# Pairwise bilinear interaction scores between feature embeddings, batch by batch

A Trainium2 kernel in raw Bass, and a series of changes to it. Each change is traced through the code, then its result is given.

The kernel handles the 2048 batch rows in 32 blocks of 64, alternating between two halves of `x` and two copies of `ft` and `bl`. The sync engine loads 20 chunks of ten features per block into a four-slot ring, the tensor engine transposes each chunk into `ft_psum`, and the vector engine copies it to `ft`. The tensor engine multiplies `ft` by the weights, the scalar engine copies the products to `bl`, and two further matmuls per row give the scores. Vector and scalar engines copy alternate pairs of rows into four `staging` slots, from which sync stores partitions 0 to 95 and gpsimd stores 96 to 99. While block n is scored, block n + 1 is transposed and multiplied, and counting semaphores order every hand-over between engines.

## The reference

~~~python
import numpy as np
import jax
import jax.numpy as jnp
def _softmax(x, axis=-1):
    return jax.nn.softmax(x, axis=axis)
def _gelu(x):
    return jax.nn.gelu(x, approximate=True)
def _silu(x):
    return jax.nn.silu(x)
def _sigmoid(x):
    return jax.nn.sigmoid(x)
def _layernorm(x, axis=-1, eps=1e-05):
    m = jnp.mean(x, axis=axis, keepdims=True)
    v = jnp.var(x, axis=axis, keepdims=True)
    return (x - m) / jnp.sqrt(v + eps)
def _scatter_add(tgt, idx, src, axis=0):
    return tgt.at[idx].add(src)
def _segment_sum(src, seg, n):
    return jax.ops.segment_sum(src, seg, n)
kernel_name = 'mk_rec_standalone_d1_rec_r8_f1486a'
def setup_inputs(seed: int=0):
    np.random.seed(seed)
    _w = jnp.asarray
    def _rec_inputs():
        import jax
        import jax.numpy as jnp
        _rk = jax.random.key(seed)
        r_feature = -0.0002422 + 0.999987 * jax.random.normal(jax.random.fold_in(_rk, 1), (2048, 200, 64), jnp.float32)
        return r_feature
    r_feature = _rec_inputs()
    def _L0_rec_setup():
        import jax, jax.numpy as jnp
        import numpy as np
        B, F, E = (256, 200, 64)
        key = jax.random.key(seed)
        k1, k2 = jax.random.split(key)
        feature = jax.random.normal(k1, (B, F, E), dtype=jnp.float32)
        weight = 0.01 * jax.random.normal(k2, (F, E, E), dtype=jnp.float32)
        return {'feature': feature, 'weight': weight}
    _L0_rec_all = _L0_rec_setup()
    _L0_rec_in = {k: v for k, v in _L0_rec_all.items() if k in ('weight',)}
    del _L0_rec_all
    return {'r_feature': r_feature, 'L0_rec_weight': _L0_rec_in['weight']}
def reference(r_feature, L0_rec_weight):
    import jax
    import jax.numpy as jnp
    def _L0_rec_ref(feature, weight):
        import jax, jax.numpy as jnp
        import numpy as np
        B, F, E = (256, 200, 64)
        bilinear = jnp.einsum('bie,ied->bid', feature, weight)
        out = jnp.einsum('bid,bjd->bij', bilinear, feature)
        return out
    y = _L0_rec_ref(r_feature, L0_rec_weight)
    return y
_drawn_inputs = setup_inputs
def setup_inputs(seed=0):
    import zlib
    import numpy as np
    out = dict(_drawn_inputs(seed))
    spreads = {}
    factors = {}
    for name, (base, spread) in spreads.items():
        noise = np.random.default_rng([zlib.crc32(name.encode()), seed]).standard_normal(out[name].shape)
        drawn = base * np.exp(spread * noise) if base else spread * noise
        out[name] = jnp.asarray(drawn.astype(out[name].dtype))
    for name, factor in factors.items():
        out[name] = (out[name] * factor).astype(out[name].dtype)
    return out
~~~

## The kernel

This version passes the check below.

~~~python
from contextlib import ExitStack
import concourse.bass as bass
from concourse import mybir
from concourse.alu_op_type import AluOpType as ALU
F32 = mybir.dt.float32
def feature_interaction(nc, feature, weight, out):
    B, F, E = feature.shape
    NB = 64
    BLOCKS = B // NB
    FH = F // 2
    CF = 10
    CH = CF // 2
    CHUNKS = F // CF
    XSLOTS = 4
    PB = 2
    PAIRS = NB // PB
    GB = 2 * PB
    GROUPS = NB // GB
    OSLOTS = 4
    FA = FH // 16 * 16
    BANK = 512
    WPARTS = 4
    WF = FH // WPARTS
    assert E == 64 and CHUNKS % XSLOTS == 0 and GROUPS % OSLOTS == 0 and BLOCKS % 2 == 0
    assert WF % CH == 0 and (CH + 1) * NB <= BANK and PB * F <= BANK
    feature_v = feature.rearrange("b f e -> b (f e)")
    weight_v = weight.rearrange("(m h) e d -> h e m d", h=2)
    out_v = out.rearrange("b (m h) j -> m b (h j)", h=2)
    ctx = ExitStack()
    with ctx:
        def sbuf(name, shape):
            return ctx.enter_context(nc.sbuf_tensor(name, shape, F32))
        def psum(name, shape):
            return ctx.enter_context(nc.psum_tensor(name, shape, F32))
        def sem(name):
            return ctx.enter_context(nc.semaphore(name))
        w = sbuf("w", [128, FH + 1, E])
        ident = sbuf("ident", [128, NB])
        x = sbuf("x", [128, XSLOTS * CF + 2, E])
        ft = [sbuf(f"ft{q}", [128, NB, F + 1]) for q in range(2)]
        bl = [sbuf(f"bl{q}", [128, NB, FH]) for q in range(2)]
        staging = sbuf("staging", [FH, OSLOTS, GB, 2, F])
        ft_psum = psum("ft_psum", [128, 2, BANK])
        bl_psum = psum("bl_psum", [128, 2, BANK])
        out_psum = [psum(f"out_psum{q}", [128, 2, BANK]) for q in range(2)]
        w_loaded = [sem(f"w_loaded{i}") for i in range(WPARTS)]
        x_loaded = [sem(f"x_loaded{i}") for i in range(XSLOTS)]
        ends_zeroed = sem("ends_zeroed")
        ident_zero = sem("ident_zero")
        ident_ready = sem("ident_ready")
        transposed = sem("transposed")
        ft_stored = sem("ft_stored")
        bilinear_done = sem("bilinear_done")
        bl_stored = sem("bl_stored")
        scores_done = sem("scores_done")
        staged_even = sem("staged_even")
        staged_odd = sem("staged_odd")
        out_written = [sem(f"out_written{i}") for i in range(OSLOTS)]
        rest_written = [sem(f"rest_written{i}") for i in range(OSLOTS)]
        block = ctx.enter_context(nc.Block())
        def transposes_after(s):
            return [k for k in range(CHUNKS) if 3 * k // 2 == s]
        def bilinear_after(s):
            return [k for k in range(CHUNKS) if 3 * k // 2 + 1 == s]
        def ring_place(k):
            return 1 + CF * (k % XSLOTS)
        def steps(engine, step, last_looped=BLOCKS - 2):
            step(0, 0)
            with engine.Fori(1, last_looped, 2) as n:
                step(n, 1)
                step(n + 1, 0)
            for n in range(last_looped + 1, BLOCKS - 1):
                step(n, n % 2)
        def wait_count(engine, semaphore, count):
            if not (isinstance(count, int) and count == 0):
                engine.wait_ge(semaphore, count)
        @block.sync
        def _(sp):
            def load_x(n, q, k):
                if not isinstance(n, int) or n > 0 or k >= XSLOTS:
                    sp.wait_ge(transposed, n * CHUNKS + k - XSLOTS + (2 if k >= XSLOTS else 1))
                before = 1 if k % XSLOTS == 0 and k > 0 else 0
                sp.dma_start(x[64 * q:64 * q + NB, ring_place(k) - before:ring_place(k) + CF, :],
                             feature_v[bass.ds(n * NB, NB), E * (CF * k - before):E * CF * (k + 1)]
                             ).then_inc(x_loaded[k % XSLOTS], 16)
            def store(n, g):
                sp.wait_ge(staged_even, n * GROUPS + g + 1)
                sp.wait_ge(staged_odd, n * GROUPS + g + 1)
                sp.dma_start(out_v[0:FA, bass.ds(n * NB + GB * g, GB), :], staging[0:FA, g % OSLOTS]
                             ).then_inc(out_written[g % OSLOTS], 16)
            AHEAD = XSLOTS - 1
            def step(n, q):
                for s in range(PAIRS):
                    for k in transposes_after(s):
                        if k + AHEAD < CHUNKS:
                            load_x(n + 1, 1 - q, k + AHEAD)
                        elif not (isinstance(n, int) and n == BLOCKS - 2):
                            load_x(n + 2, q, k + AHEAD - CHUNKS)
                    if s % 2 == 1 and s >= 3:
                        store(n, (s - 3) // 2)
                store(n, GROUPS - 1)
            load_x(0, 0, 0)
            for part in range(WPARTS):
                for h in range(2):
                    sp.dma_start(w[64 * h:64 * h + 64, WF * part + h:WF * (part + 1) + h, :],
                                 weight_v[h, :, WF * part:WF * (part + 1), :]
                                 ).then_inc(w_loaded[part], 16)
                load_x(0, 0, part + 1)
            for k in range(WPARTS + 1, CHUNKS):
                load_x(0, 0, k)
            for k in range(AHEAD):
                load_x(1, 1, k)
            steps(sp, step, BLOCKS - 4)
            for g in range(GROUPS):
                store(BLOCKS - 1, g)
            for slot in range(OSLOTS):
                sp.wait_ge(out_written[slot], 16 * BLOCKS * GROUPS // OSLOTS)
                sp.wait_ge(rest_written[slot], 16 * BLOCKS * GROUPS // OSLOTS)
        @block.gpsimd
        def _(pool):
            nc.gpsimd.memset(ident[:], 0.0).then_inc(ident_zero, 1)
            for h in range(2):
                pool.wait_ge(ident_zero, h + 1)
                nc.gpsimd.affine_select(out=ident[:], in_=ident[:], compare_op=ALU.not_equal, fill=1.0,
                                        base=-64 * h, pattern=[[-1, NB]], channel_multiplier=1
                                        ).then_inc(ident_ready if h else ident_zero, 1)
            def store_rest(n, g):
                pool.wait_ge(staged_even, n * GROUPS + g + 1)
                pool.wait_ge(staged_odd, n * GROUPS + g + 1)
                pool.dma_start(out_v[FA:FH, bass.ds(n * NB + GB * g, GB), :], staging[FA:FH, g % OSLOTS]
                               ).then_inc(rest_written[g % OSLOTS], 16)
            with pool.Fori(0, BLOCKS) as n:
                for g in range(GROUPS):
                    store_rest(n, g)
        @block.tensor
        def _(pe):
            def transposes(n, q, k):
                pe.wait_ge(x_loaded[k % XSLOTS], 16 * (n * (CHUNKS // XSLOTS) + k // XSLOTS + 1))
                wait_count(pe, ft_stored, n * CHUNKS + k)
                pe.nop(nofuse=True)
                pe.wait_ge(ident_ready, 1)
                for c in range(CF + (k == CHUNKS - 1)):
                    place = ring_place(k) + c - 1
                    bank, col = min(c // CH, 1), c - CH * min(c // CH, 1)
                    last = nc.tensor.transpose(ft_psum[:, bank, NB * col:NB * (col + 1)],
                                               x[64 * q:64 * q + NB, place:place + 2, :],
                                               ident[64 * q:64 * q + NB, :])
                last.then_inc(transposed, 1)
            def bilinear(n, q, k):
                pe.wait_ge(ft_stored, n * CHUNKS + k + 1)
                wait_count(pe, bl_stored, n * CHUNKS + k)
                if isinstance(n, int) and n == 0 and CH * k % WF == 0:
                    pe.wait_ge(w_loaded[CH * k // WF], 32)
                for c in range(CH):
                    m = CH * k + c
                    for h in range(2):
                        last = nc.tensor.matmul(bl_psum[:, h, NB * c:NB * (c + 1)],
                                                w[64 * h:64 * h + 64, m:m + 2, :],
                                                ft[q][64 * h:64 * h + 64, :, 2 * m + 1],
                                                start=True, stop=True)
                last.then_inc(bilinear_done, 1)
            def scores(n, q, s):
                if s == 0:
                    pe.wait_ge(bl_stored, n * CHUNKS + CHUNKS)
                wait_count(pe, staged_odd if s % 2 else staged_even, n * (PAIRS // 2) + s // 2)
                for b in range(PB):
                    for h in range(2):
                        last = nc.tensor.matmul(out_psum[s % 2][0:FH, h, F * b:F * (b + 1)],
                                                bl[q][64 * h:64 * h + 64, PB * s + b, :],
                                                ft[q][64 * h:64 * h + 64, PB * s + b, 1 - h:1 - h + F],
                                                start=True, stop=True)
                last.then_inc(scores_done, 1)
            def step(n, q):
                for s in range(PAIRS):
                    scores(n, q, s)
                    for k in transposes_after(s):
                        transposes(n + 1, 1 - q, k)
                    for k in bilinear_after(s):
                        bilinear(n + 1, 1 - q, k)
            pe.wait_ge(ends_zeroed, 1)
            transposes(0, 0, 0)
            for k in range(1, CHUNKS):
                transposes(0, 0, k)
                bilinear(0, 0, k - 1)
            bilinear(0, 0, CHUNKS - 1)
            steps(pe, step)
            for s in range(PAIRS):
                scores(BLOCKS - 1, 1, s)
        def stage_pair(engine, copy, staged, n, s):
            g = s // 2
            engine.wait_ge(scores_done, n * PAIRS + s + 1)
            uses = n * (GROUPS // OSLOTS) + g // OSLOTS
            wait_count(engine, out_written[g % OSLOTS], 16 * uses)
            wait_count(engine, rest_written[g % OSLOTS], 16 * uses)
            b = PB * (s % 2)
            copy(staging[:, g % OSLOTS, b:b + PB, :, :].rearrange("p b h j -> p h b j"),
                 out_psum[s % 2][0:FH, :, 0:PB * F].rearrange("p h (b j) -> p h b j", j=F)
                 ).then_inc(staged, 1)
        @block.vector
        def _(dve):
            def store_ft(n, q, k):
                dve.wait_ge(transposed, n * CHUNKS + k + 1)
                if k == CHUNKS - 1:
                    nc.vector.tensor_copy(ft[q][:, :, F], ft_psum[:, 1, CH * NB:(CH + 1) * NB])
                nc.vector.tensor_copy(
                    ft[q][:, :, CF * k:CF * (k + 1)].rearrange("p b (g c) -> p g b c", g=2),
                    ft_psum[:, :, 0:CH * NB].rearrange("p g (c b) -> p g b c", b=NB)
                    ).then_inc(ft_stored, 1)
            def step(n, q):
                for s in range(PAIRS):
                    if s % 2 == 0:
                        stage_pair(dve, nc.vector.tensor_copy, staged_even, n, s)
                    for k in transposes_after(s):
                        store_ft(n + 1, 1 - q, k)
            nc.vector.memset(x[:, 0, :], 0.0)
            nc.vector.memset(x[:, XSLOTS * CF + 1, :], 0.0)
            nc.vector.memset(w[0:64, FH, :], 0.0)
            nc.vector.memset(w[64:128, 0, :], 0.0).then_inc(ends_zeroed, 1)
            for k in range(CHUNKS):
                store_ft(0, 0, k)
            steps(dve, step)
            for s in range(0, PAIRS, 2):
                stage_pair(dve, nc.vector.tensor_copy, staged_even, BLOCKS - 1, s)
        @block.scalar
        def _(act):
            def store_bl(n, q, k):
                act.wait_ge(bilinear_done, n * CHUNKS + k + 1)
                for h in range(2):
                    last = nc.scalar.copy(bl[q][64 * h:64 * h + 64, :, CH * k:CH * (k + 1)],
                                          bl_psum[64 * h:64 * h + 64, h, 0:CH * NB].rearrange(
                                              "p (c b) -> p b c", b=NB))
                last.then_inc(bl_stored, 1)
            def step(n, q):
                for s in range(PAIRS):
                    if s % 2 == 1:
                        stage_pair(act, nc.scalar.copy, staged_odd, n, s)
                    for k in bilinear_after(s):
                        store_bl(n + 1, 1 - q, k)
            for k in range(CHUNKS):
                store_bl(0, 0, k)
            steps(act, step)
            for s in range(1, PAIRS, 2):
                stage_pair(act, nc.scalar.copy, staged_odd, BLOCKS - 1, s)
def kernel(r_feature, L0_rec_weight):
    import numpy as np
    import concourse.bacc as bacc
    from concourse.bass_utils import run_bass_kernel_spmd
    nc = bacc.Bacc("TRN2", target_bir_lowering=False, num_devices=1, dynamic_dma_scratch_size=4096)
    feature = np.ascontiguousarray(r_feature)
    weight = np.ascontiguousarray(L0_rec_weight)
    B, F, _ = feature.shape
    feature_dram = nc.dram_tensor("feature_dram", feature.shape, F32, kind="ExternalInput").ap()
    weight_dram = nc.dram_tensor("weight_dram", weight.shape, F32, kind="ExternalInput").ap()
    out_dram = nc.dram_tensor("out_dram", (B, F, F), F32, kind="ExternalOutput").ap()
    feature_interaction(nc, feature_dram, weight_dram, out_dram)
    done = run_bass_kernel_spmd(nc, [{"feature_dram": feature, "weight_dram": weight}], core_ids=[0])
    return done.results[0]["out_dram"]
~~~

## The check

Each version is built for the chip and then run in the instruction-level simulator with its race detector on. The run must end, and the outputs must be finite and agree with the reference within bounds. A version can fail by a data race (a PSUM bank conflict among them), a semaphore race, a deadlock, NaN or inf, wrong values, a read of memory that it has not written, or a refusal by the build. The simulator fills memory that was never written with NaN and refuses most reads of bytes that still belong to an earlier tile.

## Change 1, to the kernel above

~~~diff
--- before.py
+++ after.py
@@ -56,7 +56,6 @@
         staged_even = sem("staged_even")
         staged_odd = sem("staged_odd")
         out_written = [sem(f"out_written{i}") for i in range(OSLOTS)]
-        rest_written = [sem(f"rest_written{i}") for i in range(OSLOTS)]
         block = ctx.enter_context(nc.Block())
         def transposes_after(s):
             return [k for k in range(CHUNKS) if 3 * k // 2 == s]
@@ -64,21 +63,18 @@
             return [k for k in range(CHUNKS) if 3 * k // 2 + 1 == s]
         def ring_place(k):
             return 1 + CF * (k % XSLOTS)
-        def steps(engine, step, last_looped=BLOCKS - 2):
-            step(0, 0)
-            with engine.Fori(1, last_looped, 2) as n:
-                step(n, 1)
-                step(n + 1, 0)
-            for n in range(last_looped + 1, BLOCKS - 1):
-                step(n, n % 2)
-        def wait_count(engine, semaphore, count):
-            if not (isinstance(count, int) and count == 0):
-                engine.wait_ge(semaphore, count)
+        def steps(engine, step):
+            with engine.Fori(0, BLOCKS // 2 - 1) as it:
+                step(2 * it, 0)
+                step(2 * it + 1, 1)
+            step(BLOCKS - 2, 0)
         @block.sync
         def _(sp):
             def load_x(n, q, k):
-                if not isinstance(n, int) or n > 0 or k >= XSLOTS:
-                    sp.wait_ge(transposed, n * CHUNKS + k - XSLOTS + (2 if k >= XSLOTS else 1))
+                if k >= XSLOTS:
+                    sp.wait_ge(transposed, n * CHUNKS + k - XSLOTS + 2)
+                elif not isinstance(n, int):
+                    sp.wait_ge(transposed, (n - 1) * CHUNKS)
                 before = 1 if k % XSLOTS == 0 and k > 0 else 0
                 sp.dma_start(x[64 * q:64 * q + NB, ring_place(k) - before:ring_place(k) + CF, :],
                              feature_v[bass.ds(n * NB, NB), E * (CF * k - before):E * CF * (k + 1)]
@@ -110,14 +106,17 @@
                 load_x(0, 0, k)
             for k in range(AHEAD):
                 load_x(1, 1, k)
-            steps(sp, step, BLOCKS - 4)
+            steps(sp, step)
             for g in range(GROUPS):
                 store(BLOCKS - 1, g)
             for slot in range(OSLOTS):
-                sp.wait_ge(out_written[slot], 16 * BLOCKS * GROUPS // OSLOTS)
-                sp.wait_ge(rest_written[slot], 16 * BLOCKS * GROUPS // OSLOTS)
+                sp.wait_ge(out_written[slot], 32 * BLOCKS * GROUPS // OSLOTS)
         @block.gpsimd
         def _(pool):
+            nc.gpsimd.memset(x[:, 0, :], 0.0)
+            nc.gpsimd.memset(x[:, XSLOTS * CF + 1, :], 0.0)
+            nc.gpsimd.memset(w[0:64, FH, :], 0.0)
+            nc.gpsimd.memset(w[64:128, 0, :], 0.0).then_inc(ends_zeroed, 1)
             nc.gpsimd.memset(ident[:], 0.0).then_inc(ident_zero, 1)
             for h in range(2):
                 pool.wait_ge(ident_zero, h + 1)
@@ -128,7 +127,7 @@
                 pool.wait_ge(staged_even, n * GROUPS + g + 1)
                 pool.wait_ge(staged_odd, n * GROUPS + g + 1)
                 pool.dma_start(out_v[FA:FH, bass.ds(n * NB + GB * g, GB), :], staging[FA:FH, g % OSLOTS]
-                               ).then_inc(rest_written[g % OSLOTS], 16)
+                               ).then_inc(out_written[g % OSLOTS], 16)
             with pool.Fori(0, BLOCKS) as n:
                 for g in range(GROUPS):
                     store_rest(n, g)
@@ -136,8 +135,7 @@
         def _(pe):
             def transposes(n, q, k):
                 pe.wait_ge(x_loaded[k % XSLOTS], 16 * (n * (CHUNKS // XSLOTS) + k // XSLOTS + 1))
-                wait_count(pe, ft_stored, n * CHUNKS + k)
-                pe.nop(nofuse=True)
+                pe.wait_ge(ft_stored, n * CHUNKS + k)
                 pe.wait_ge(ident_ready, 1)
                 for c in range(CF + (k == CHUNKS - 1)):
                     place = ring_place(k) + c - 1
@@ -148,7 +146,7 @@
                 last.then_inc(transposed, 1)
             def bilinear(n, q, k):
                 pe.wait_ge(ft_stored, n * CHUNKS + k + 1)
-                wait_count(pe, bl_stored, n * CHUNKS + k)
+                pe.wait_ge(bl_stored, n * CHUNKS + k)
                 if isinstance(n, int) and n == 0 and CH * k % WF == 0:
                     pe.wait_ge(w_loaded[CH * k // WF], 32)
                 for c in range(CH):
@@ -162,7 +160,7 @@
             def scores(n, q, s):
                 if s == 0:
                     pe.wait_ge(bl_stored, n * CHUNKS + CHUNKS)
-                wait_count(pe, staged_odd if s % 2 else staged_even, n * (PAIRS // 2) + s // 2)
+                pe.wait_ge(staged_odd if s % 2 else staged_even, n * (PAIRS // 2) + s // 2)
                 for b in range(PB):
                     for h in range(2):
                         last = nc.tensor.matmul(out_psum[s % 2][0:FH, h, F * b:F * (b + 1)],
@@ -189,9 +187,7 @@
         def stage_pair(engine, copy, staged, n, s):
             g = s // 2
             engine.wait_ge(scores_done, n * PAIRS + s + 1)
-            uses = n * (GROUPS // OSLOTS) + g // OSLOTS
-            wait_count(engine, out_written[g % OSLOTS], 16 * uses)
-            wait_count(engine, rest_written[g % OSLOTS], 16 * uses)
+            engine.wait_ge(out_written[g % OSLOTS], 32 * (n * (GROUPS // OSLOTS) + g // OSLOTS))
             b = PB * (s % 2)
             copy(staging[:, g % OSLOTS, b:b + PB, :, :].rearrange("p b h j -> p h b j"),
                  out_psum[s % 2][0:FH, :, 0:PB * F].rearrange("p h (b j) -> p h b j", j=F)
@@ -212,10 +208,6 @@
                         stage_pair(dve, nc.vector.tensor_copy, staged_even, n, s)
                     for k in transposes_after(s):
                         store_ft(n + 1, 1 - q, k)
-            nc.vector.memset(x[:, 0, :], 0.0)
-            nc.vector.memset(x[:, XSLOTS * CF + 1, :], 0.0)
-            nc.vector.memset(w[0:64, FH, :], 0.0)
-            nc.vector.memset(w[64:128, 0, :], 0.0).then_inc(ends_zeroed, 1)
             for k in range(CHUNKS):
                 store_ft(0, 0, k)
             steps(dve, step)
~~~

The change merges rest_written into out_written with doubled counts, starts the step loop at block 0, rewrites the waits in load_x, moves the four end memsets to gpsimd and drops the nop in transposes. Two things are to be checked: whether each x_loaded semaphore has only one load in flight when transposes waits on it, and whether ends_zeroed reaches 1 only after all four memsets have landed.

`transposes(0, 0, 17)` waits for `x_loaded[1]` at 16 * 5 = 80, the loads of chunks 1, 5, 9, 13 and 17. In the prologue `load_x(0, 0, 19)` waits for 17 transposes, chunks 0 to 16. `load_x(1, 1, 1)` then takes neither branch, because k is below `XSLOTS` and n is an integer. It adds 16 to the same semaphore with chunk 17's load possibly in flight. That is a fault, but it lies 17 transposes into the run.

No transpose starts before `pe.wait_ge(ends_zeroed, 1)`, so the gpsimd memsets come earlier, and no wait stands between them. `x[:, XSLOTS * CF + 1, :]` covers 128 partitions, of which core 4 writes 64 to 79. `w[64:128, 0, :]` starts at partition 64, and core k serves an instruction's own partitions 16k to 16k + 15, so core 0 writes 64 to 79.

The Trainium skill's GPSIMD page says that consecutive Pool instructions are no barrier between Q7 cores. Core 0 can therefore write into those 16 partitions while core 4 is still writing there, and the two writes are unordered.

Verdict: it fails with a data race.

Result: the version failed with a data race.

~~~text
RaceCondition: Serialization hazard (Pool instruction with Q7 core 4 writing SBUF partitions 64-79 then Pool instruction with Q7 core 0 writing SBUF partitions 64-79): the earlier instruction is Pool instruction #6 and engine Pool is only synchronized with Pool instructions through #4 when the current instruction issues; two Q7 cores both reading, or both writing, the same 16 SBUF partitions at the same time can corrupt data and hang the Pool engine (seen on trn2 hardware). Make the Pool engine wait for the earlier instruction's completion before it issues the current one.
Earlier instruction:
I-922 :  PL Memset out=[dt.float32@x_set+2624:[[2688, 128], [1, 64]]] mode=Const constant=0 
Current instruction:
I-924 :  PL Memset out=[dt.float32@w_set+413696:[[6464, 64], [1, 64]]] mode=Const constant=0  update:S[ends_zeroed]++1
~~~

## Change 2, to the kernel above

~~~diff
--- before.py
+++ after.py
@@ -190,8 +190,8 @@
             g = s // 2
             engine.wait_ge(scores_done, n * PAIRS + s + 1)
             uses = n * (GROUPS // OSLOTS) + g // OSLOTS
-            wait_count(engine, out_written[g % OSLOTS], 16 * uses)
-            wait_count(engine, rest_written[g % OSLOTS], 16 * uses)
+            engine.wait_ge(out_written[g % OSLOTS], 16 * uses)
+            engine.wait_ge(rest_written[g % OSLOTS], 16 * uses)
             b = PB * (s % 2)
             copy(staging[:, g % OSLOTS, b:b + PB, :, :].rearrange("p b h j -> p h b j"),
                  out_psum[s % 2][0:FH, :, 0:PB * F].rearrange("p h (b j) -> p h b j", j=F)
~~~

In stage_pair the change replaces the two wait_count calls on out_written and rest_written with direct wait_ge calls, so that a count of zero also becomes a wait. Two things are to be checked: whether a wait_ge with the constant count zero builds and is satisfied at once, and whether the waits still keep each staging slot from being overwritten before both of its stores have read it.

`uses` is n * 4 + g // 4. It is the integer 0 only in `step(0, 0)` for g = 0 to 3. That makes eight `stage_pair` calls, s = 0, 2, 4, 6 on the vector engine and 1, 3, 5, 7 on the scalar engine, with two zero waits each. `wait_count` already passed every other count to `wait_ge`, so these 16 waits are all that is new. Zero is an ordinary threshold, and a semaphore that counts up from 0 meets it at once. The first increments come from stores that wait for `staged_even` and `staged_odd`, hence after these waits.

Each slot is used four times per block. `store` reads partitions 0 to 95 and adds 16 to `out_written`; `store_rest` reads 96 to 99 and adds 16 to `rest_written`. Both wait for the even and odd copies of their own group, so the stores of use u follow the copies of use u. When those copies wait for 16 * u, only u earlier stores have been issued on each semaphore. Reaching 16 * u therefore means that all of them have finished, and no slot is overwritten early.

Verdict: it passes the check.

Result: the version passed the check.

## Change 3, to the kernel above

~~~diff
--- before.py
+++ after.py
@@ -56,7 +56,6 @@
         staged_even = sem("staged_even")
         staged_odd = sem("staged_odd")
         out_written = [sem(f"out_written{i}") for i in range(OSLOTS)]
-        rest_written = [sem(f"rest_written{i}") for i in range(OSLOTS)]
         block = ctx.enter_context(nc.Block())
         def transposes_after(s):
             return [k for k in range(CHUNKS) if 3 * k // 2 == s]
@@ -64,21 +63,18 @@
             return [k for k in range(CHUNKS) if 3 * k // 2 + 1 == s]
         def ring_place(k):
             return 1 + CF * (k % XSLOTS)
-        def steps(engine, step, last_looped=BLOCKS - 2):
-            step(0, 0)
-            with engine.Fori(1, last_looped, 2) as n:
-                step(n, 1)
-                step(n + 1, 0)
-            for n in range(last_looped + 1, BLOCKS - 1):
-                step(n, n % 2)
-        def wait_count(engine, semaphore, count):
-            if not (isinstance(count, int) and count == 0):
-                engine.wait_ge(semaphore, count)
+        def steps(engine, step):
+            with engine.Fori(0, BLOCKS // 2 - 1) as it:
+                step(2 * it, 0)
+                step(2 * it + 1, 1)
+            step(BLOCKS - 2, 0)
         @block.sync
         def _(sp):
             def load_x(n, q, k):
-                if not isinstance(n, int) or n > 0 or k >= XSLOTS:
-                    sp.wait_ge(transposed, n * CHUNKS + k - XSLOTS + (2 if k >= XSLOTS else 1))
+                if k >= XSLOTS:
+                    sp.wait_ge(transposed, n * CHUNKS + k - XSLOTS + 2)
+                elif not isinstance(n, int):
+                    sp.wait_ge(transposed, (n - 1) * CHUNKS)
                 before = 1 if k % XSLOTS == 0 and k > 0 else 0
                 sp.dma_start(x[64 * q:64 * q + NB, ring_place(k) - before:ring_place(k) + CF, :],
                              feature_v[bass.ds(n * NB, NB), E * (CF * k - before):E * CF * (k + 1)]
@@ -110,12 +106,11 @@
                 load_x(0, 0, k)
             for k in range(AHEAD):
                 load_x(1, 1, k)
-            steps(sp, step, BLOCKS - 4)
+            steps(sp, step)
             for g in range(GROUPS):
                 store(BLOCKS - 1, g)
             for slot in range(OSLOTS):
-                sp.wait_ge(out_written[slot], 16 * BLOCKS * GROUPS // OSLOTS)
-                sp.wait_ge(rest_written[slot], 16 * BLOCKS * GROUPS // OSLOTS)
+                sp.wait_ge(out_written[slot], 32 * BLOCKS * GROUPS // OSLOTS)
         @block.gpsimd
         def _(pool):
             nc.gpsimd.memset(ident[:], 0.0).then_inc(ident_zero, 1)
@@ -128,7 +123,7 @@
                 pool.wait_ge(staged_even, n * GROUPS + g + 1)
                 pool.wait_ge(staged_odd, n * GROUPS + g + 1)
                 pool.dma_start(out_v[FA:FH, bass.ds(n * NB + GB * g, GB), :], staging[FA:FH, g % OSLOTS]
-                               ).then_inc(rest_written[g % OSLOTS], 16)
+                               ).then_inc(out_written[g % OSLOTS], 16)
             with pool.Fori(0, BLOCKS) as n:
                 for g in range(GROUPS):
                     store_rest(n, g)
@@ -136,7 +131,7 @@
         def _(pe):
             def transposes(n, q, k):
                 pe.wait_ge(x_loaded[k % XSLOTS], 16 * (n * (CHUNKS // XSLOTS) + k // XSLOTS + 1))
-                wait_count(pe, ft_stored, n * CHUNKS + k)
+                pe.wait_ge(ft_stored, n * CHUNKS + k)
                 pe.nop(nofuse=True)
                 pe.wait_ge(ident_ready, 1)
                 for c in range(CF + (k == CHUNKS - 1)):
@@ -148,7 +143,7 @@
                 last.then_inc(transposed, 1)
             def bilinear(n, q, k):
                 pe.wait_ge(ft_stored, n * CHUNKS + k + 1)
-                wait_count(pe, bl_stored, n * CHUNKS + k)
+                pe.wait_ge(bl_stored, n * CHUNKS + k)
                 if isinstance(n, int) and n == 0 and CH * k % WF == 0:
                     pe.wait_ge(w_loaded[CH * k // WF], 32)
                 for c in range(CH):
@@ -162,7 +157,7 @@
             def scores(n, q, s):
                 if s == 0:
                     pe.wait_ge(bl_stored, n * CHUNKS + CHUNKS)
-                wait_count(pe, staged_odd if s % 2 else staged_even, n * (PAIRS // 2) + s // 2)
+                pe.wait_ge(staged_odd if s % 2 else staged_even, n * (PAIRS // 2) + s // 2)
                 for b in range(PB):
                     for h in range(2):
                         last = nc.tensor.matmul(out_psum[s % 2][0:FH, h, F * b:F * (b + 1)],
@@ -189,9 +184,7 @@
         def stage_pair(engine, copy, staged, n, s):
             g = s // 2
             engine.wait_ge(scores_done, n * PAIRS + s + 1)
-            uses = n * (GROUPS // OSLOTS) + g // OSLOTS
-            wait_count(engine, out_written[g % OSLOTS], 16 * uses)
-            wait_count(engine, rest_written[g % OSLOTS], 16 * uses)
+            engine.wait_ge(out_written[g % OSLOTS], 32 * (n * (GROUPS // OSLOTS) + g // OSLOTS))
             b = PB * (s % 2)
             copy(staging[:, g % OSLOTS, b:b + PB, :, :].rearrange("p b h j -> p h b j"),
                  out_psum[s % 2][0:FH, :, 0:PB * F].rearrange("p h (b j) -> p h b j", j=F)
~~~

The change merges rest_written into out_written with doubled counts, starts the step loop at block 0, replaces wait_count by wait_ge and rewrites the waits in load_x. Two things are to be checked: whether the out_written counts in stage_pair prove that both stores of a staging slot have finished, and whether each x_loaded semaphore has only one load in flight when transposes waits on it.

Use u of a staging slot has `stage_pair` wait for `out_written` at 32 * u. Each earlier use adds 16 from `store` and 16 from `store_rest`. Both stores of use u wait for `staged_even` and `staged_odd`, which follow both copies and hence both waits for 32 * u. Only 2 * u stores can then have been issued on the slot, so 32 * u is reached only when every one has finished. As arithmetic, the merged count holds.

`transposes(0, 0, 17)` waits for `x_loaded[1]` at 16 * (0 + 4 + 1) = 80, the loads of chunks 1, 5, 9, 13 and 17 of block 0. On sync, `load_x(0, 0, 19)` waits for 17 transposes, which end with chunk 16. `load_x(1, 1, 1)` follows with k below `XSLOTS` and an integer n, so it meets neither `wait_ge`. It raises `x_loaded[1]` from 80 to 96 with nothing to place it after the wait for 80.

By the Trainium skill's DMA page, two DMAs in flight on one semaphore can mix their engine increments. The count of 80 may include part of block 1's load while part of chunk 17 is missing.

Verdict: it fails with a semaphore race.

Result: the version failed with a semaphore race.

~~~text
SemaphoreRace: SP (I-97) increments semaphore 105:x_loaded1 from 80 to 96 and is not ordered after PE (I-1586)'s wait for it >= 80, which can be met by SP (I-91) (incremented it to 80) and also by this update: on hardware the wait may pass after either.
~~~

## Change 4, on top of change 2

~~~diff
--- before.py
+++ after.py
@@ -64,16 +64,11 @@
             return [k for k in range(CHUNKS) if 3 * k // 2 + 1 == s]
         def ring_place(k):
             return 1 + CF * (k % XSLOTS)
-        def steps(engine, step, last_looped=BLOCKS - 2):
-            step(0, 0)
-            with engine.Fori(1, last_looped, 2) as n:
-                step(n, 1)
-                step(n + 1, 0)
-            for n in range(last_looped + 1, BLOCKS - 1):
-                step(n, n % 2)
-        def wait_count(engine, semaphore, count):
-            if not (isinstance(count, int) and count == 0):
-                engine.wait_ge(semaphore, count)
+        def steps(engine, step):
+            with engine.Fori(0, BLOCKS // 2 - 1) as it:
+                step(2 * it, 0)
+                step(2 * it + 1, 1)
+            step(BLOCKS - 2, 0)
         @block.sync
         def _(sp):
             def load_x(n, q, k):
@@ -110,7 +105,7 @@
                 load_x(0, 0, k)
             for k in range(AHEAD):
                 load_x(1, 1, k)
-            steps(sp, step, BLOCKS - 4)
+            steps(sp, step)
             for g in range(GROUPS):
                 store(BLOCKS - 1, g)
             for slot in range(OSLOTS):
@@ -136,7 +131,7 @@
         def _(pe):
             def transposes(n, q, k):
                 pe.wait_ge(x_loaded[k % XSLOTS], 16 * (n * (CHUNKS // XSLOTS) + k // XSLOTS + 1))
-                wait_count(pe, ft_stored, n * CHUNKS + k)
+                pe.wait_ge(ft_stored, n * CHUNKS + k)
                 pe.nop(nofuse=True)
                 pe.wait_ge(ident_ready, 1)
                 for c in range(CF + (k == CHUNKS - 1)):
@@ -148,7 +143,7 @@
                 last.then_inc(transposed, 1)
             def bilinear(n, q, k):
                 pe.wait_ge(ft_stored, n * CHUNKS + k + 1)
-                wait_count(pe, bl_stored, n * CHUNKS + k)
+                pe.wait_ge(bl_stored, n * CHUNKS + k)
                 if isinstance(n, int) and n == 0 and CH * k % WF == 0:
                     pe.wait_ge(w_loaded[CH * k // WF], 32)
                 for c in range(CH):
@@ -162,7 +157,7 @@
             def scores(n, q, s):
                 if s == 0:
                     pe.wait_ge(bl_stored, n * CHUNKS + CHUNKS)
-                wait_count(pe, staged_odd if s % 2 else staged_even, n * (PAIRS // 2) + s // 2)
+                pe.wait_ge(staged_odd if s % 2 else staged_even, n * (PAIRS // 2) + s // 2)
                 for b in range(PB):
                     for h in range(2):
                         last = nc.tensor.matmul(out_psum[s % 2][0:FH, h, F * b:F * (b + 1)],
@@ -200,22 +195,15 @@
         def _(dve):
             def store_ft(n, q, k):
                 dve.wait_ge(transposed, n * CHUNKS + k + 1)
-                if k == CHUNKS - 1:
-                    nc.vector.tensor_copy(ft[q][:, :, F], ft_psum[:, 1, CH * NB:(CH + 1) * NB])
-                nc.vector.tensor_copy(
-                    ft[q][:, :, CF * k:CF * (k + 1)].rearrange("p b (g c) -> p g b c", g=2),
-                    ft_psum[:, :, 0:CH * NB].rearrange("p g (c b) -> p g b c", b=NB)
-                    ).then_inc(ft_stored, 1)
+                nc.vector.tensor_copy(ft[q][:, :, CF * k:CF * (k + 1)],
+                                      ft_psum[k % 2][:, 0:CF * NB].rearrange("p (m b) -> p b m", b=NB)
+                                      ).then_inc(ft_stored, 1)
             def step(n, q):
                 for s in range(PAIRS):
                     if s % 2 == 0:
                         stage_pair(dve, nc.vector.tensor_copy, staged_even, n, s)
                     for k in transposes_after(s):
                         store_ft(n + 1, 1 - q, k)
-            nc.vector.memset(x[:, 0, :], 0.0)
-            nc.vector.memset(x[:, XSLOTS * CF + 1, :], 0.0)
-            nc.vector.memset(w[0:64, FH, :], 0.0)
-            nc.vector.memset(w[64:128, 0, :], 0.0).then_inc(ends_zeroed, 1)
             for k in range(CHUNKS):
                 store_ft(0, 0, k)
             steps(dve, step)
@@ -225,11 +213,10 @@
         def _(act):
             def store_bl(n, q, k):
                 act.wait_ge(bilinear_done, n * CHUNKS + k + 1)
-                for h in range(2):
-                    last = nc.scalar.copy(bl[q][64 * h:64 * h + 64, :, CH * k:CH * (k + 1)],
-                                          bl_psum[64 * h:64 * h + 64, h, 0:CH * NB].rearrange(
-                                              "p (c b) -> p b c", b=NB))
-                last.then_inc(bl_stored, 1)
+                to = bl[q][:, :, :].rearrange("p b (h m) -> p h b m", h=2)
+                nc.scalar.copy(to[:, :, :, CF * k:CF * (k + 1)],
+                               bl_psum[:, :, 0:CF * NB].rearrange("p h (m b) -> p h b m", b=NB)
+                               ).then_inc(bl_stored, 1)
             def step(n, q):
                 for s in range(PAIRS):
                     if s % 2 == 1:
@@ -245,7 +232,7 @@
     import numpy as np
     import concourse.bacc as bacc
     from concourse.bass_utils import run_bass_kernel_spmd
-    nc = bacc.Bacc("TRN2", target_bir_lowering=False, num_devices=1, dynamic_dma_scratch_size=4096)
+    nc = bacc.Bacc("TRN2", target_bir_lowering=False, num_devices=1)
     feature = np.ascontiguousarray(r_feature)
     weight = np.ascontiguousarray(L0_rec_weight)
     B, F, _ = feature.shape
~~~

The change starts the step loop at block 0, rewrites the copies in store_ft and store_bl, removes the four vector memsets with their ends_zeroed increment, and leaves the DMA scratch size at its default. Two things are to be checked: whether every slice in those copies lies within ft_psum, bl_psum, ft and bl as laid out, and whether all SBUF tensors fit beside the default scratch.

`bl[q]` is [128, 64, 100], so its m axis after the split has 50 places, while `CF * k:CF * (k + 1)` reaches 190:200. `0:CF * NB` asks for 640 columns of a 512-column bank. `ft_psum[k % 2]` picks a partition and not a bank, and no line increments `ends_zeroed`, for which the tensor engine waits. These faults lie in the engine bodies, which come after `nc.Block()` is entered. The `sbuf` calls stand before it.

Per partition, `w` takes 101 * 64 * 4 = 25856 bytes, `ident` 256 and `x` 42 * 64 * 4 = 10752. The two `ft` take 102912 and the two `bl` 51200. That is 190976 bytes before `staging`, which needs 4 * 4 * 2 * 200 * 4 = 25600, for 216576 in all.

The Trainium skill's SBUF page gives 224 KiB per partition on trn2, less 16 KiB of DMA descriptor scratch. The 208 KiB that remain are 212992 bytes, and the argument that held the scratch to 4096 is gone. No more than 22016 bytes are left for the 25600 of `staging`, so its allocation fails first.

Verdict: the build refuses it.

Result: the version was refused by the build.

~~~text
AssertionError: ran out of SBUF while allocating tensor staging (dt.float32[100, 4, 4, 2, 200]); need 25600B, have 21856B (base=207488, top=229344)
  line 242, in kernel: feature_interaction(nc, feature_dram, weight_dram, out_dram)
  line 42, in feature_interaction: staging = sbuf("staging", [FH, OSLOTS, GB, 2, F])
  line 32, in sbuf: return ctx.enter_context(nc.sbuf_tensor(name, shape, F32))
~~~

## Change 5, to the kernel above

~~~diff
--- before.py
+++ after.py
@@ -136,9 +136,7 @@
         def _(pe):
             def transposes(n, q, k):
                 pe.wait_ge(x_loaded[k % XSLOTS], 16 * (n * (CHUNKS // XSLOTS) + k // XSLOTS + 1))
-                wait_count(pe, ft_stored, n * CHUNKS + k)
-                pe.nop(nofuse=True)
-                pe.wait_ge(ident_ready, 1)
+                pe.wait_ge(ft_stored, n * CHUNKS + k)
                 for c in range(CF + (k == CHUNKS - 1)):
                     place = ring_place(k) + c - 1
                     bank, col = min(c // CH, 1), c - CH * min(c // CH, 1)
@@ -148,7 +146,7 @@
                 last.then_inc(transposed, 1)
             def bilinear(n, q, k):
                 pe.wait_ge(ft_stored, n * CHUNKS + k + 1)
-                wait_count(pe, bl_stored, n * CHUNKS + k)
+                pe.wait_ge(bl_stored, n * CHUNKS + k)
                 if isinstance(n, int) and n == 0 and CH * k % WF == 0:
                     pe.wait_ge(w_loaded[CH * k // WF], 32)
                 for c in range(CH):
~~~

In transposes the change drops the nop and the ident_ready wait, and there and in bilinear it replaces wait_count by wait_ge. Two things are to be checked: whether the x_loaded and ft_stored waits alone still hold back every read of x and every overwrite of ft_psum, and whether ident is fully written by gpsimd before the first transpose reads it.

`transposes` waits for `x_loaded[k % XSLOTS]` at 16 * (n * 5 + k // 4 + 1), the full count of every load into that slot up to chunk k. It then waits for `ft_stored` at n * 20 + k, so the vector engine has copied every earlier chunk out of `ft_psum`. For n = 0, k = 0 that count is 0 and is met at once, with nothing yet to preserve; `bl_stored` at 0 is the same. The dropped nop moved no data and signalled nothing. Reads of `x` and overwrites of `ft_psum` stay held back.

`ident` is written by three gpsimd instructions: a memset and two `affine_select` passes, the second of which increments `ident_ready`. The deleted `pe.wait_ge(ident_ready, 1)` was the only wait on that semaphore. Before `transposes(0, 0, 0)` the tensor engine now waits for `ends_zeroed` from the vector engine, `x_loaded[0]` from a sync load and `ft_stored` at 0. None of these depends on gpsimd.

The first transpose therefore reads `ident[0:64, :]` with no order against the second `affine_select`, which writes all of `ident`. On a chip it could multiply by an unfinished identity.

Verdict: it fails with a data race.

Result: the version failed with a data race.

~~~text
RaceCondition: Single-core race (core 0)
READ(ident) without proper synchronization with prior op WRITE(ident) which is Pool instruction #8, but this READ is only synchronized with Pool instructions through #4.
Prior Instruction I-1121 :  PL TensorScalarAffineSelect out=[dt.float32@ident_set:[[64, 128], [1, 64]]] in=[R[Pool_val_1065353216_1122], dt.float32@ident_set:[[64, 128], [1, 64]]] base=-64 pattern=[[-1, 64]] channel_multiplier=1 compare_op=AluOpType.not_equal fill_value=nan  update:S[ident_ready]++1
Current Instruction I-1346 :  PE Matmult wait:S[ft_stored]>=0 out=[dt.float32@ft_psum_set:[[1024, 128], [1, 64]]] in=[dt.float32@ident_set:[[64, 64], [1, 64]], dt.float32@x_set:[[2688, 64], [1, 128]]] start_tensor_calc=True stop_tensor_calc=True is_transpose=True tile_size=(64, 128) tile_position=(0, 0) 
~~~
